# A change to a kernel

A Trainium2 kernel in raw Bass. Each change is traced through the code before it is run; then its result is given, and at the end why.

## The inputs

From the reference program:

~~~python
kernel_name = 'mk_decoder_postln_d2_seqx_r8_729a65'
~~~

The reference program's inputs, by name, type and shape:

~~~text
x: float32 [4, 256, 256]
itok_BxS_13_99985: int32 [4, 256]
ctx_2048: float32 [4, 256, 256]
itok_BxS_0_1023: int32 [4, 256]
L0_attn_Wq: float32 [256, 256]
L0_attn_Wk: float32 [256, 256]
L0_attn_Wv: float32 [256, 256]
L0_attn_Wo: float32 [256, 256]
L0_ffn_U: float32 [8, 256, 64]
L0_ffn_V: float32 [8, 64, 256]
L0_ffn_W1: float32 [256, 256]
L0_ffn_b1: float32 [256]
L0_ffn_W2: float32 [256, 8]
L0_ffn_b2: float32 [8]
L1_attn_proj_in_w: float32 [256, 256]
L1_attn_proj_in_b: float32 [256]
L1_attn_proj_out_w: float32 [256, 256]
L1_attn_proj_out_b: float32 [256]
L1_attn_A: float32 [256, 16]
L1_attn_B_w: float32 [16, 256]
L1_attn_C_w: float32 [256, 16]
L1_attn_D_param: float32 [256]
L1_xattn_W_kvc: float32 [256, 64]
L1_xattn_W_dq: float32 [256, 96]
L1_xattn_W_uq: float32 [96, 2048]
L1_xattn_W_qr: float32 [96, 1024]
L1_xattn_W_uk: float32 [64, 2048]
L1_xattn_W_kr: float32 [64, 64]
L1_xattn_W_uv: float32 [64, 2048]
L1_xattn_W_o: float32 [2048, 256]
L1_ffn_gate_w: float32 [16, 256]
L1_ffn_w_gate: float32 [16, 176, 256]
L1_ffn_w_up: float32 [16, 176, 256]
L1_ffn_w_down: float32 [16, 256, 176]
~~~

## The kernel

This version passes the check below. Parts that the changes do not touch are left out, as marked.

~~~python
def build(nc, d, out):
    import numpy as np
    from concourse import mybir
    from contextlib import ExitStack
    f32, f32r, bf16 = mybir.dt.float32, mybir.dt.float32r, mybir.dt.bfloat16
    i32, u16 = mybir.dt.int32, mybir.dt.uint16
    ALU = mybir.AluOpType
    ACT = mybir.ActivationFunctionType
    AX = mybir.AxisListType.X
    B, S, D = 4, 256, 256
    P = 128
    T = B * S
    NT = T // P
    DC = D // P
    HALF = 512
    NH = 16
    NPAIR = NH // 2
    PAD = 32
    HD0 = 16
    EPS = 1e-5
    QC, KVC = 96, 64
    MLA_SCALE = float((128 + 64) ** -0.5)
    ST = 16
# ... lines 24 to 28 left out
    NEG = -float(np.frombuffer(np.uint32(np.float32(1e30).view(np.uint32) & 0xFFFF0000).tobytes(), np.float32)[0])
    LATQ = 5
    KROPE = (3, 0, 1, 2)
    LAG = {"a4_": 4}
    RING = {"a4_": 5}
# ... lines 34 to 39 left out
    with ctx:
        def sb(name, shape, dt=f32):
            return ctx.enter_context(nc.sbuf_tensor(name, shape, dt))
        sems = {}
        def sem(name):
            if name not in sems:
                sems[name] = ctx.enter_context(nc.semaphore(name))
            return sems[name]
        x_tok = sb("x_tok", [P, NT, D])
        xT = sb("xT", [P, DC, T])
        A = sb("A", [P, 16384])
        parts = sb("parts", [P, 10752], f32r)
        C = sb("C", [P, 8192])
# ... lines 53 to 55 left out
        ident = sb("ident", [P, P])
        ident_b = sb("ident_b", [P, P], bf16)
        qk_fold = sb("qk_fold", [QC, NPAIR, P])
        vo_fold = sb("vo_fold", [P, NPAIR, D])
        neg_max = sb("neg_max", [P, 6, 2])
        row_sum = sb("row_sum", [P, 6, 2])
        row_rec = sb("row_rec", [P, 6, 2])
        stats = sb("stats", [P, NT, 6])
        meanvar = sb("meanvar", [P, NT, 2])
        veps = sb("veps", [P, NT])
        rstd = sb("rstd", [P, NT])
        minus_half = sb("minus_half", [P, NT])
        vecs = sb("vecs", [P, 8, 2])
        rows = sb("rows", [1, 8 + 256 + 128])
# ... lines 70 to 76 stand in the diff
        piecesT = sb("piecesT", [48, T], bf16)
        sel_e = sb("sel_e", [48, P], bf16)
        rope = sb("rope", [P, 2, 2, HD0])
        seg_i = sb("seg_i", [P, NT], i32)
        seg_f = sb("seg_f", [P, NT])
        top8 = sb("top8", [P, NT, 8])
        psum = ctx.enter_context(nc.psum_tensor("psum", [P, 8, 512], f32))
        bank = [psum[:, i, :] for i in range(8)]
        def view(t, at, shape, dt=None):
            n = 1
            for k in shape[1:]:
                n *= k
            v = t[0:shape[0], at:at + n]
            if len(shape) == 3:
                v = v.rearrange("p (a b) -> p a b", a=shape[1])
            if len(shape) == 4:
                v = v.rearrange("p (a b c) -> p a b c", a=shape[1], b=shape[2])
            return v
        ctx_flat = ctxT[:, :, :, :].rearrange("p b c t -> p (b c t)")
        mask_m = ctx_flat[:, 0:1024].bitcast(bf16).rearrange("p (i k) -> p i k", i=NT)
# ... lines 97 to 99 left out
        distance = ctx_flat[:, 1664:1920]
# ... lines 101 to 116 left out
        vT = view(C, 5888, [P, DC, 512])
        uw = view(C, 6912, [P, 4, D])
        causal = sb("causal", [P, P])
        causal_b = sb("causal_b", [P, P], bf16)
        w_uqT = view(A, 8192, [P, NH, QC])
        w_ukT = view(A, 9728, [P, NH, KVC])
        w_uvT = view(A, 10752, [P, NH, KVC])
        w_o = view(A, 11776, [P, NH, D])
        row_copy = view(C, 0, [P, 2, 512])
        tid_f = view(C, 3584, [P, T])
        emask = [view(C, 1024 + 512 * e, [P, 512]).bitcast(bf16) for e in range(E0)]
        tid_i = tid_f.bitcast(i32)
        lt_tmp = view(C, 4608, [P, 512]).bitcast(bf16)
        free_T = probsT[:, :, :, :, :].rearrange("p a b c d -> p (a b c d)")
# ... lines 131 to 137 stand in the diff
        bc_s = view(A, 2048, [P, 2, HALF])
# ... lines 139 to 149 stand in the diff
        keys_b = view(C, 1024, [P, T])
        kv_tok = view(C, 2048, [P, NT, KVC])
        wqr_raw = view(C, 3584, [QC, NPAIR, P])
        wqr_swp = view(C, 4608, [QC, NPAIR, P])
        w_dq = view(C, 5632, [P, DC, QC])
        w_kvc = view(C, 5824, [P, DC, P])
        w_kr = view(C, 6080, [KVC, 2, P])
        tab_kc = view(C, 6336, [P, S])
        tab_ks = view(C, 6592, [P, S])
        iota4 = view(C, 6848, [P, 256])
        ropes = view(C, 7104, [P, 2, 512])
# ... lines 161 to 180 left out
        def bc(ap, n, dim=1):
            v = ap.unsqueeze(dim)
            shape = list(v.shape)
            shape[dim] = n
            return v.broadcast_to(shape)
# ... lines 186 to 198 left out
        def scan_unit(n):
            return n // 4 % 4, n // 16, n % 4
        SCAN_UNITS = 2 * ST
        def scale_tokens(eng, n, tiles, scale_op, done):
            q, half, j = scan_unit(n)
            if n % 16 == 0:
                eng.wait_ge(sem("s_delta"), half + 1)
                eng.wait_ge(sem("x_p"), 2 * (half + 1))
            if n >= 4:
                eng.wait_ge(sem("s_uT"), 2 * (n - 3))
            for i in tiles:
                at = ST * (4 * half + i) + 4 * q + j
                last = scale_op(scaled[:, n % 4, i, :], x_p[:, 4 * half + i, :], small[:, 3, at:at + 1])
            last.then_inc(sem(done), 1)
        AT_ONCE = {"a4_": 1}
# ... lines 214 to 218 left out
        def copy_probs(eng, n, v, causal_keys, copy, which):
            g, kcs = v // 2, 1 + v % 2 if causal_keys else 2
            G = g // AT_ONCE[n]
            eng.wait_ge(sem(n + "tr"), v + 1)
            if G >= 2:
                eng.wait_ge(sem(n + "av"), G - 1)
            src = bank[2 + v % 2][:, 0:kcs * 256].rearrange("p (k j q) -> p k j q", k=kcs, j=2)
            copy(pT_slot(n, g)[:, 0:kcs, :, (v % 2) * P:(v % 2 + 1) * P], src
                 ).then_inc(sem(n + "pT" + which), 1)
        def group_at(n, step):
            G, r = divmod(step, 2 * AT_ONCE[n])
# ... lines 230 to 253 left out
        def _(sp):
            def load(name, dst, src=None):
                sp.dma_start(dst, d[name] if src is None else src).then_inc(sem(GROUP[name]), 16)
            def load_x(k, cols):
                sp.dma_start(xT[:, :, cols], d["xT"][:, :, cols]).then_inc(sem(f"ld_xT{k}"), 16)
# ... lines 259 to 314 left out
        def _(pe):
            mm = pe.matmul
            def product3(o, left, right, first, last):
                for n, (l, r) in enumerate(((0, 0), (1, 0), (0, 1))):
                    ins = mm(o, left[l], right[r], start=first and n == 0, stop=last and n == 2,
                             skip_group_check=True)
# ... lines 321 to 346 left out
            def attention(n, scores, apply, causal_keys, ring, filler=None):
                U = 2 * B * NPAIR
                for u in range(U + LAG[n] + 2 + 2 * AT_ONCE[n]):
# ... lines 350 to 366 left out
                    G = group_at(n, u - LAG[n] - 1 - 2 * AT_ONCE[n])
                    if G is not None:
                        pe.wait_ge(sem(n + "pTa"), AT_ONCE[n] * (G + 1))
                        pe.wait_ge(sem(n + "pTd"), AT_ONCE[n] * (G + 1))
                        if G >= 2:
                            pe.wait_ge(sem(n + "oT"), G - 1)
                        apply(G, bank[(4, 6)[G % 2]]).then_inc(sem(n + "av"), 1)
            def turn(i):
# ... lines 375 to 377 left out
                for w in range(2):
                    for c in range(4):
                        at = NH * PAD * w + c * P
# ... lines 381 to 402 left out
            def row_scores(o, qt):
# ... lines 404 to 411 left out
                for g in range(4):
                    diagonal = psum[:, g, 0:2 * keys].rearrange("p (c k) -> p c k", c=2)[:, :, qt * P:keys]
                    last = mm(diagonal, ident_b[:, :], bc(causal_b[:, :], 2), start=False, stop=True,
                              skip_group_check=True)
# ... lines 416 to 434 left out
            def apply0(o):
                b, c0 = oct_at(o)
                pe.wait_ge(sem("a0_cut"), 2 * (o + 1))
                for cc in range(2):
                    for kt in range(2):
                        probs_of = expT0[o % 2] if kt == 0 else expT1[o % 2]
                        queries = (2 - kt) * P
                        for g in range(4):
                            at = (2 * g + cc) * queries
# ... lines 444 to 553 left out
            def mixing(k):
# ... lines 555 to 558 left out
                for i in range(4):
                    for j in range(2):
                        at = 8 * (4 * half + i) + 2 * c + j
# ... lines 562 to 565 left out
            def fold(f):
# ... lines 567 to 569 left out
                for p in range(4 * f, 4 * f + 4) if f < 2 else range(2 * f - 4, 2 * f - 2):
                    for j in range(2):
                        h = 2 * p + j
                        if f < 2:
                            at = (p % 4) * P + (1 - j) * KVC
# ... lines 575 to 602 left out
            def out2(i, o):
                pe.wait_ge(sem("f_vx"), 4 * (i // 4 + 1))
                pe.wait_ge(sem("f_bc_s"), 8)
                for c in range(4):
                    last = mm(o, vxa[:, c, i * P:(i + 1) * P], uw[:, c, :], start=(c == 0), stop=(c == 3))
                return last
            close(2, out2)
            loaded(pe, "pinT", "wBT", "Cw2", "poutT")
# ... lines 611 to 613 left out
                    proj(bank[4 * half + c][:, :], pinT, c * P, half).then_inc(sem("s_xp"), 1)
            def step_sizes(half):
                pe.wait_ge(sem("s_xpT"), 2 * (half + 1))
                o = bank[(2, 7)[half]]
# ... lines 618 to 628 stand in the diff
                        for c in range(DC):
                            last = pe.transpose(o[:, (2 * i + c) * P:(2 * i + c + 1) * P],
                                                xpT[:, c, at:at + P], ident[:, :])
                    last.then_inc(sem("s_xp_t"), 1)
            def transposes3(n):
                for name in ("s_scaled_a", "s_scaled_p"):
                    pe.wait_ge(sem(name), n + 1)
                for c in range(DC):
# ... lines 637 to 639 left out
                    for i in range(4):
                        last = pe.transpose(bank[m % 4][:, i * P:(i + 1) * P],
                                            scaled[:, n % 4, i, c * P:(c + 1) * P], ident[:, :])
                    last.then_inc(sem("s_uT"), 1)
            def state_sums(G):
                q, half = G % 4, G // 4
# ... lines 646 to 659 stand in the diff
                    last = mm(out3_bank(i), xpT[:, c, i * P:(i + 1) * P], poutT[:, c, :],
                              start=(c == 0), stop=(c == DC - 1))
                return last
            def key_latents(half):
                for c in range(DC):
                    last = mm(bank[4 + half][:, :], w_kvc[:, c, :],
                              ctxT[:, 2 * half:2 * half + 2, c, :], start=(c == 0), stop=(c == DC - 1))
                last.then_inc(sem("k_lat"), 1)
            def latents_by_token():
                pe.wait_ge(sem("k_latT"), 4)
                for i in range(NT):
                    last = pe.transpose(bank[4][:, KVC * i:KVC * i + KVC], keys_b[0:KVC, i * P:(i + 1) * P],
                                        ident[0:KVC, 0:KVC])
# ... lines 673 to 688 left out
            def query_pair(n):
                rhs = [qc_parts[:, r, n // NPAIR * S:(n // NPAIR + 1) * S] for r in range(2)]
# ... lines 691 to 697 left out
                product3(rope[:, 0:S], left(wqr_raw_parts), rhs, True, True)
                product3(rope[:, S:2 * S], left(wqr_swp_parts), rhs, True, True).then_inc(sem("q_rope"), 1)
                product3(lat[:, 0:S], left(qk_parts), rhs, True, True).then_inc(sem("q_l"), 1)
            in_proj(0)
            step_sizes(0)
            pe.wait_ge(sem("s_xpT"), 2)
# ... lines 704 to 710 stand in the diff
                if n % 4 == 1 and n > 4:
# ... lines 712 to 732 stand in the diff
                    key_ropes(1, 1)
                if n == 18:
                    pe.wait_ge(sem("kr_out"), 4)
                    outputs(0)
# ... lines 737 to 774 left out
            def scores4(u, o):
# ... lines 776 to 780 left out
                for j in range(2):
                    last = mm(o3[:, j, :], qm[:, query_slot(NPAIR * b + p) + j, qt * P:(qt + 1) * P],
                              (keys_a, keys_b)[j][:, b * S:(b + 1) * S], start=True, stop=True,
                              skip_group_check=True)
                return last
            def apply4(g, o):
                b = g // 8
                for kc in range(2):
                    for j in range(2):
                        last = mm(o[KVC * j:KVC * j + KVC, 0:S], kv_tok[:, 2 * b + kc, :],
                                  probsT[:, g % 2, kc, j, :], start=(kc == 0), stop=(kc == 1),
                                  skip_group_check=True)
                return last
            pe.wait_ge(sem("s_scan"), 2 * SCAN_UNITS - 2)
# ... lines 795 to 797 left out
            pe.wait_ge(sem("a4_oT"), B * NPAIR)
# ... lines 799 to 805 left out
            def gate_up(k):
# ... lines 807 to 812 left out
                for w, name in enumerate(("m_g", "m_u")):
                    if k == 1 and w == 1:
                        pe.wait_ge(sem("m_sub"), 1)
                    for dc in range(DC):
                        at = (DC * w + dc) * P
# ... lines 818 to 862 left out
        def _(dve):
            tt, ts, stt, cp = dve.tensor_tensor, dve.tensor_scalar, dve.scalar_tensor_tensor, dve.tensor_copy
            chain = [0]
            def link(ins):
                chain[0] += 1
                ins.then_inc(sem("dve_chain"), 1)
                dve.wait_ge(sem("dve_chain"), chain[0])
# ... lines 870 to 881 left out
            def normalise(k, i):
                dve.wait_ge(sem("ln_v"), 8 * k + i + 1)
                dve.wait_ge(sem("ln_rstd"), 2 * k + i // 4 + 1)
                ts(x_tok[:, i, :], x_tok[:, i, :], meanvar[:, i, 0:1], rstd[:, i:i + 1],
                   ALU.subtract, ALU.mult).then_inc(sem("ln_x"), 1)
# ... lines 887 to 900 left out
            def softmax_small(n, lg, w, e_row):
# ... lines 902 to 904 left out
                tt(sh(0), lg, bc(col, w, 2), ALU.add).then_inc(sem(n + "sub"), 1)
# ... lines 906 to 947 left out
            def low_part0(i):
                dve.wait_ge(sem("operand_hi"), i + 1)
                name, whole, both = SPLIT0[i]
                tt(both[:, 1], whole, both[:, 0].bitcast(f32), ALU.subtract).then_inc(sem("operand_lo"), 1)
# ... lines 952 to 969 left out
            for i in range(2, NT):
                rotate(i)
                if i == 2:
                    loaded(dve, "ident")
                    cp(ident_b[:, :], ident[:, :]).then_inc(sem("const_b"), 1)
                    cp(causal_b[:, :], causal[:, :]).then_inc(sem("const_b"), 1)
            def expert_masks(step):
# ... lines 977 to 979 left out
                elif step == 1:
                    ts(emask[0], tid_f, float(PER_EXPERT), None, ALU.is_lt).then_inc(sem("emask"), 1)
                elif step in (2, 4):
                    link(ts(lt_tmp, tid_f, float(PER_EXPERT * (step // 2 + 1)), None, ALU.is_lt))
                elif step in (3, 5):
                    e = step // 2
                    stt(emask[e], tid_f, float(PER_EXPERT * e), lt_tmp, ALU.is_ge, ALU.mult).then_inc(sem("emask"), 1)
                    dve.wait_ge(sem("emask"), e + 1)
                elif step == 6:
                    ts(emask[3], tid_f, float(PER_EXPERT * 3), None, ALU.is_ge).then_inc(sem("emask"), 1)
# ... lines 990 to 999 left out
            def queries_with_maxima(o):
                b, c0 = oct_at(o)
                dve.wait_ge(sem("a0_qm"), o + 1)
                cp(qT[:, c0:c0 + 2, b * S:(b + 1) * S], psum[:, 4:6, S:2 * S]).then_inc(sem("a0_qmT"), 1)
            def heads_out(o):
                b, c0 = oct_at(o)
                cp(oT[:, c0:c0 + 2, b * S:(b + 1) * S], psum[:, 6:8, S:2 * S]).then_inc(sem("a0_oT"), 1)
# ... lines 1007 to 1029 left out
            for k in range(16):
                half = k // 8
                dve.wait_ge(sem("r_silu"), k + 1)
                tt(hid0[:, k % 8, half * HALF:(half + 1) * HALF], silu0[:, k % 4, :], bank[k % 4][:, :],
                   ALU.mult).then_inc(sem("r_mul"), 1)
# ... lines 1035 to 1038 left out
            for k in range(8):
                c, half = k % 4, k // 4
                dve.wait_ge(sem("f_v"), k + 1)
                dve.wait_ge(sem("f_bc_s"), k + 1)
                tt(vxa[:, c, half * HALF:(half + 1) * HALF], bc_s[:, k % 2, :], bank[(2 + k) % 4][:, :],
# ... lines 1044 to 1071 stand in the diff
                residual(3, i, 2.0, out3_bank)
            def query_low(half):
                hh = slice(half * HALF, (half + 1) * HALF)
                dve.wait_ge(sem("operand_hi"), QC_AT + half + 1)
                tt(qc_parts[:, 1, hh], latent_bank(half)[0:QC, :], qc_parts[:, 0, hh].bitcast(f32), ALU.subtract
                   ).then_inc(sem("operand_lo"), 1)
            def rotate_pair(n):
# ... lines 1079 to 1082 left out
                tt(ropes[:, n % 2, 0:S], rope[:, 0:S], tab_qc, ALU.mult)
                tt(ropes[:, n % 2, S:2 * S], rope[:, S:2 * S], tab_qs, ALU.mult).then_inc(sem("q_mul"), 1)
            for w in range(2):
                dve.wait_ge(sem("s_xp_t"), w + 1)
# ... lines 1087 to 1096 stand in the diff
                if m == 41:
                    residual3(0)
                    residual3(1)
                if m == 43:
# ... lines 1101 to 1103 left out
                    for i in range(4):
                        normalise(3, i)
                if m == 57:
                    query_low(0)
# ... lines 1108 to 1113 stand in the diff
                if u == 1:
                    merge(1)
                if u in (2, 3):
                    for i in (2 * u, 2 * u + 1):
                        residual3(i)
                if u == 5:
                    for i in range(4, NT):
# ... lines 1121 to 1129 stand in the diff
            link(softmax_small("m_", bank[3][:, 0:128].rearrange("p (i w) -> p i w", w=16), 16, 3))
            sc3 = small[:, 3, :].rearrange("p (i w) -> p i w", w=16)
            r3 = lambda r: small[:, r, :].rearrange("p (i w) -> p i w", w=16)
            for i in range(NT):
                last = dve.max(top8[:, i, :], sc3[:, i, :])
            link(last)
            thr = top8[:, :, TOPK - 1].unsqueeze(2).broadcast_to([P, NT, NE])
            link(tt(r3(4), sc3, thr, ALU.is_gt))
            link(tt(r3(5), sc3, thr, ALU.is_equal))
            link(dve.tensor_reduce(small[:, 11, 24:32], r3(4), axis=AX, op=ALU.add))
            loaded(dve, "reset")
            link(dve.tensor_tensor_scan(small[:, 6, :], reset[:, :], small[:, 5, :], 0.0, ALU.mult, ALU.add))
            link(tt(r3(7), r3(6), bc(small[:, 11, 24:32], NE, 2), ALU.add))
            link(stt(small[:, 8, :], small[:, 7, :], float(TOPK), small[:, 5, :], ALU.is_le, ALU.mult))
# ... lines 1144 to 1146 left out
            def low_part(k):
                dve.wait_ge(sem("m_hi"), k + 1)
                tt(hid_parts[:, k % HID, 1, :], hid1[:, k % 2, :], hid_parts[:, k % HID, 0, :].bitcast(f32),
                   ALU.subtract).then_inc(sem("m_lo"), 1)
# ... lines 1151 to 1176 left out
            for i in range(NT):
                dve.wait_ge(sem("ln_v"), 40 + i + 1)
                dve.wait_ge(sem("ln_rstd"), 10 + i // 4 + 1)
                ts(x_tok[:, i, :], x_tok[:, i, :], meanvar[:, i, 0:1], rstd[:, i:i + 1],
                   ALU.subtract, ALU.mult).then_inc(sem("ln_x"), 1)
        @block.scalar
        def _(act):
            af = act.activation
            def ln_out(k, half):
                for q in (2 * half, 2 * half + 1):
# ... lines 1187 to 1189 left out
                    af(dst, src, ACT.Copy).then_inc(sem("ln_xT"), 1)
            def attention(n, causal_keys, ring, out_of, extra=None):
                U = 2 * B * NPAIR
                for u in range(U + LAG[n] + 3 + 2 * AT_ONCE[n]):
# ... lines 1194 to 1196 left out
                    if u < U:
# ... lines 1198 to 1202 left out
                        for j in range(2):
                            slot = probs_slot(n, u)[:, j, 0:keys]
                            scores = bank[ring[u % len(ring)]][:, j * 256:j * 256 + keys] if causal_keys else slot
                            last = af(slot, scores, ACT.Exp,
                                      bias=neg_max[:, u % RING[n], j:j + 1],
                                      accum_out=row_sum[:, u % RING[n], j:j + 1])
                        last.then_inc(sem(n + "exp"), 1)
                    G = group_at(n, u - LAG[n] - 2 - 2 * AT_ONCE[n])
                    if G is not None:
                        act.wait_ge(sem(n + "av"), G + 1)
                        dst, src = out_of(G)
                        af(dst, src, ACT.Copy).then_inc(sem(n + "oT"), 1)
                    if extra:
                        extra(u)
            for name, whole, both in SPLIT0:
# ... lines 1218 to 1221 left out
                af(both[:, 0], whole, ACT.Copy).then_inc(sem("operand_hi"), 1)
# ... lines 1223 to 1228 left out
            for i in range(NT):
# ... lines 1230 to 1236 left out
                if i == 3:
                    loaded(act, "decay")
                    af(decay[:, :, :], decay[:, :, :], ACT.Sigmoid).then_inc(sem("decayed"), 1)
                    act.wait_ge(sem("decayed"), 1)
                    af(veps[:, 0:1], decay[:, 0, 0:1], ACT.Exp)
            def half_of_rows(o):
                act.wait_ge(sem("a0_s1"), o + 1)
                af(row_copy, psum[:, 2:4, :], ACT.Copy).then_inc(sem("a0_half"), 1)
# ... lines 1245 to 1250 left out
            for o in range(OCTS):
# ... lines 1252 to 1254 left out
                for pair in (1, 0):
                    exponentials(expT0, o, 2 * S, pair).then_inc(sem("a0_exp0"), 1)
                act.wait_ge(sem("a0_k1"), o + 1)
                exponentials(expT1, o, S, 1).then_inc(sem("a0_exp1"), 1)
                if o + 1 < OCTS:
                    act.wait_ge(sem("a0_qmT"), o + 2)
                exponentials(expT1, o, S, 0).then_inc(sem("a0_exp1"), 1)
# ... lines 1262 to 1275 left out
            for k in range(4):
# ... lines 1277 to 1280 left out
                af(h1T[:, c, half * HALF:(half + 1) * HALF], bank[c][:, :], ACT.Relu,
                   bias=vecs[:, 0, c:c + 1]).then_inc(sem("f_hT"), 1)
            act.wait_ge(sem("f_sub"), 1)
            af(small[:, 1, 0:64], small[:, 0, 0:64], ACT.Exp).then_inc(sem("f_e"), 1)
            for f in range(6):
                act.wait_ge(sem("fold"), f + 1)
                o = bank[6 + f % 2]
                if f < 2:
                    af(qk_fold[:, 4 * f:4 * f + 4, :], o[0:QC, :].rearrange("p (a b) -> p a b", a=4),
                       ACT.Copy, scale=MLA_SCALE).then_inc(sem("fold_out"), 1)
                else:
                    af(vo_fold[:, 2 * f - 4:2 * f - 2, :], o[:, :].rearrange("p (a b) -> p a b", a=2),
                       ACT.Copy).then_inc(sem("fold_out"), 1)
            for k in range(8):
                act.wait_ge(sem("f_bc"), k + 1)
                if k >= 2:
# ... lines 1297 to 1323 stand in the diff
                act.wait_ge(sem("k_lat"), half + 1)
                af(keys_b[0:64, hh], bank[4 + half][0:64, :], ACT.Copy).then_inc(sem("k_latT"), 1)
                af(keys_a[64:128, hh], bank[4 + half][64:128, :], ACT.Copy).then_inc(sem("k_latT"), 1)
            def ropes_out(half, r):
                act.wait_ge(sem("k_rope"), 2 * half + r + 1)
                if half:
                    act.wait_ge(sem("k_add"), 2)
                af(ropes[:, r, :], bank[5 - r][:, :], ACT.Copy).then_inc(sem("kr_out"), 1)
            def query_high(half):
# ... lines 1333 to 1338 stand in the diff
                act.wait_ge(sem("q_l"), n + 1)
                af(qm[0:64, at + 1, :], lat[0:64, 0:S], ACT.Copy)
                af(qm[64:128, at, :], lat[64:128, 0:S], ACT.Copy).then_inc(sem("q_lat"), 1)
# ... lines 1342 to 1369 stand in the diff
                    ropes_out(1, 1)
                if n == 18:
                    sums_out(0)
                if n == 27:
                    ln_out(3, 0)
                if n == 20:
                    af(small[:, 0, 0:1], small[:, 1, 0:1], ACT.Exp)
                if n == 28:
# ... lines 1378 to 1383 stand in the diff
            def latent_next(u):
                if u in QUERIES_AT:
                    latent_pair(QUERIES_AT[u])
                if u == TURNS_AT:
# ... lines 1388 to 1390 left out
            def out_of4(g):
                b, p = g // 8, g % 8
                return om[:, p, b * S:(b + 1) * S], bank[(4, 6)[g % 2]][:, 0:S]
            attention("a4_", False, (0, 1), out_of4, latent_next)
            for half in range(2):
# ... lines 1396 to 1398 left out
                af(x_parts[:, 0, :, hh], xT[:, :, hh], ACT.Copy).then_inc(sem("operand_hi"), 1)
            act.wait_ge(sem("m_sub"), 1)
            af(small[:, 1, :], small[:, 0, :], ACT.Exp).then_inc(sem("m_e"), 1)
# ... lines 1402 to 1406 left out
            def high_part(k):
# ... lines 1408 to 1410 left out
                af(hid_parts[:, k % HID, 0, :], hid1[:, k % 2, :], ACT.Copy).then_inc(sem("m_hi"), 1)
# ... lines 1412 to 1426 left out
        def _(pool):
            step = [0]
            def link(ins):
                step[0] += 1
                ins.then_inc(sem("pool_chain"), 1)
                pool.wait_ge(sem("pool_chain"), step[0])
# ... lines 1433 to 1456 left out
            for i in range(NT):
                pool.wait_ge(sem("rope_read"), i + 1)
                straight, swapped = (t.rearrange("p (h w) -> p h w", w=HD0) for t in turned[i % 2])
                pool.tensor_tensor(heads[:, i, :, 0:HD0], straight, swapped, ALU.add).then_inc(sem("roped"), 1)
            for o in range(OCTS):
                for name, exps, queries in (("a0_exp0", expT0, S), ("a0_exp1", expT1, P)):
# ... lines 1463 to 1468 left out
            for k in range(16):
                half, e = k // 8, k // 2 % 4
                hh = slice(half * HALF, (half + 1) * HALF)
                pool.wait_ge(sem("r_mul"), k + 1)
                pool.tensor_tensor(hid0[:, k % 8, hh], hid0[:, k % 8, hh], emask[e][:, hh], ALU.mult
# ... lines 1474 to 1488 stand in the diff
            def rotate_keys(half):
                pool.wait_ge(sem("kr_out"), 2 * half + 2)
                for r in range(2):
                    raw_r = ropes[:, r, :].rearrange("p (b s) -> p b s", b=2)
                    last = pool.tensor_tensor(raw_r, raw_r, bc((tab_kc, tab_ks)[r], 2), ALU.mult)
                link(last)
                hh = slice(half * HALF, (half + 1) * HALF)
                pool.tensor_tensor(keys_a[0:64, hh], ropes[0:64, 0, :], ropes[0:64, 1, :], ALU.add
                                   ).then_inc(sem("k_add"), 1)
                pool.wait_ge(sem("k_add"), 2 * half + 1)
# ... lines 1499 to 1504 stand in the diff
                pool.tensor_scalar(mask_m[:, i, :], distance, 16.0, NEG, ALU.is_gt, ALU.mult).then_inc(sem("mask"), 1)
                pool.wait_ge(sem("mask"), i + 1)
            def add_pair(n):
                at = query_slot(n)
                pool.wait_ge(sem("q_mul"), n + 1)
                link(pool.tensor_tensor(qm[0:64, at, :], ropes[0:64, n % 2, 0:S],
                                        ropes[0:64, n % 2, S:2 * S], ALU.add))
                pool.tensor_tensor(qm[64:128, at + 1, :], ropes[64:128, n % 2, 0:S],
# ... lines 1513 to 1526 stand in the diff
                    both_parts(wqr_raw_parts, wqr_raw).then_inc(sem("q_split"), 1)
                if n == 19:
                    rotate_keys(1)
                if n == 22:
# ... lines 1531 to 1542 stand in the diff
                if u in QUERIES_AT:
                    if u:
                        pool.wait_ge(sem("a4_norm"), u)
                    add_pair(QUERIES_AT[u])
# ... lines 1547 to 1551 left out
            def split_weights(c):
                w = raw[c % RAW]
                pool.wait_ge(sem(f"ld_raw{c % RAW}"), 16 * (c // RAW + 1))
                for words, both, r in ((slice(0, GU), gu_parts, c % 2),
# ... lines 1556 to 1565 left out
            for half in range(2):
# ... lines 1567 to 1569 left out
                pool.tensor_tensor(x_parts[:, 1, :, hh], xT[:, :, hh], x_parts[:, 0, :, hh].bitcast(f32),
                                   ALU.subtract).then_inc(sem("operand_lo"), 1)
# ... lines 1572 to 1574 left out
def laid_out(x):
# ... lines 1576 to 1579 left out
    def chunks(w):
        return w.reshape(-1, 128, w.shape[-1]).transpose(1, 0, 2)
# ... lines 1582 to 1598 left out
    o["w_uvT"] = a["L1_xattn_W_uv"].reshape(64, 16, 128).transpose(2, 1, 0)
    o["w_o"] = a["L1_xattn_W_o"].reshape(16, 128, 256).transpose(1, 0, 2)
    o["ctxT"] = a["ctx_2048"].transpose(2, 0, 1).reshape(2, 128, 4, 256).transpose(1, 2, 0, 3)
    o["w1"] = chunks(a["L0_ffn_W1"])
    o["vT"] = chunks(a["L0_ffn_V"].reshape(512, 256).T)
    o["uw"] = chunks(a["L0_ffn_U"].transpose(0, 2, 1).reshape(512, 256))
    o["w2s"] = chunks(a["L0_ffn_W2"])
    vecs = np.zeros((128, 8, 2), f)
    vecs[:, 0] = a["L0_ffn_b1"].reshape(2, 128).T
    vecs[:, 1] = a["L1_attn_proj_in_b"].reshape(2, 128).T
    vecs[:, 2] = a["L1_attn_D_param"].reshape(2, 128).T
    o["vecs"] = vecs
    o["rows"] = np.concatenate([a["L0_ffn_b2"], a["L1_attn_proj_out_b"], np.ones(128, f)])[None]
# ... lines 1612 to 1622 stand in the diff
    r = np.arange(64)
    swp = (r + 32) % 64
    wqr = a["L1_xattn_W_qr"].reshape(96, 16, 64)
    o["wqr_raw"] = wqr.reshape(96, 8, 128)
    o["wqr_swp"] = wqr[:, :, swp].reshape(96, 8, 128)
    o["w_dq"] = chunks(a["L1_xattn_W_dq"])
    o["w_kvc"] = chunks(np.tile(a["L1_xattn_W_kvc"], (1, 2)))
    kr = a["L1_xattn_W_kr"]
    o["w_kr"] = np.stack([np.tile(kr, (1, 2)), np.tile(kr[:, swp], (1, 2))], axis=1)
    inv = (1.0 / 10000.0 ** (np.arange(32, dtype=f) / 32)).astype(f)
    ang = np.arange(256, dtype=f)[:, None] * inv
    c, s = np.cos(ang).T.astype(f), np.sin(ang).T.astype(f)
    o["tab_kc"] = np.concatenate([c, c, c, c])
    o["tab_ks"] = np.concatenate([-s, s, -s, s])
    scale = f(192 ** -0.5)
    o["tab_qc"] = o["tab_kc"] * scale
    o["tab_qs"] = o["tab_ks"] * scale
    o["iota4"] = np.tile(np.arange(256, dtype=f) + 4, (128, 1))
# ... lines 1641 to 1660 left out
~~~

## The check

Each version is built for the chip and then run in the instruction-level simulator with its race detector on. The run must end, and the outputs must be finite and agree with the reference within bounds. A version can fail by a data race, a semaphore race, a deadlock, NaN or inf, wrong values, a read of memory that it has not written, or a refusal by the build. The simulator fills memory that was never written with NaN and refuses most reads of bytes that still belong to an earlier tile. The race detector takes semaphore waits and drains, with what follows from them, as order. Queue order serves between TensorE's matmuls and transposes, except in the row-tile case below; on another engine it does not order a compute instruction's write after an earlier compute instruction's read, whatever the distance. It also counts as data races, when nothing orders them, two engines on one PSUM bank and 32-partition quadrant, reads included; two matmuls from different row tiles of one tiling mode into one bank and quadrant; and two Pool instructions in which different Q7 cores both read or both write the same 16 partitions, the cores being counted from each operand's start partition. A wait on an engine's compute instruction covers its earlier compute instructions. Most reads of SBUF or PSUM bytes last written under another tensor's name are refused, padding included.

## Change 1, to the kernel above

~~~diff
--- before.py
+++ after.py
@@ -70,7 +70,8 @@
         small = sb("small", [P, 12, 128])
         small_b = sb("small_b", [P, 128], bf16)
         decay = sb("decay", [P, DC, ST])
-        wBT = sb("wBT", [P, DC, ST])
+        wBT = sb("wBT", [P, DC, ST + 1])
+        decay2 = sb("decay2", [P, DC, ST])
         wgateT = sb("wgateT", [P, DC, NE])
         w2s = sb("w2s", [P, DC, 8])
         pieces = sb("pieces", [P, NT, 48])
@@ -131,7 +132,7 @@
         free_P = probs[:, :, :, :].rearrange("p a b c -> p (a b c)")
         pinT = view(free_T, 0, [P, DC, D])
         poutT = view(free_T, 512, [P, DC, D])
-        Cw2 = view(free_T, 1024, [P, DC, P])
+        Cw2 = view(free_T, 1024, [P, 2 * DC, P])
         hid0 = view(A, 0, [P, 8, T])
         silu0 = probs[:, 0:4].rearrange("p r a b -> p r (a b)")
         h1T = view(A, 0, [P, DC, T])
@@ -139,11 +140,15 @@
         vxa = view(A, 4096, [P, 4, T])
         xpT = view(A, 0, [P, DC, T])
         x_p = view(A, 2048, [P, NT, D])
-        hs = view(A, 4096, [P, 2 * DC * 4, 2 * S]).rearrange("p (h c j) t -> p h c j t", h=2, c=DC)
+        PAIRS = S // 2
+        hs_flat = view(A, 4096, [P, 2 * DC * 4 * 2, PAIRS + 1])
+        hs = hs_flat.rearrange("p (h c j b) t -> p h c j b t", h=2, c=DC, j=4)
         scaled = view(A, 12288, [P, 4, 1024]).rearrange("p r (i d) -> p r i d", i=4)
-        zT = [view(free_P, 0, [P, HALF]), view(C, 3584, [P, HALF])]
+        zT = [view(t, at, [P, 2 * (PAIRS + 1)]).rearrange("p (b t) -> p b t", b=2) for t, at in ((free_P, 0), (C, 3584))]
         half_bias = view(free_P, 1024, [P, D])
-        zsel = view(C, 2560, [P, 4, 32])
+        fresh = view(free_P, 1280, [P, NT, 32])
+        even_u = view(free_P, 1536, [P, 4, 2 * PAIRS])
+        zsel = view(C, 2560, [P, DC * ST, 32]).rearrange("p (c s) w -> p c s w", c=DC)
         qm = view(A, 8192, [P, 2 * NH, S])
         om = view(A, 0, [P, NPAIR, T])
         keys_a = view(C, 0, [P, T])
@@ -618,11 +623,11 @@
                 for i in range(4):
                     at = (4 * half + i) * P
                     for c in range(DC):
-                        last = mm(o[:, ST * i:ST * (i + 1)], xpT[:, c, at:at + P], wBT[:, c, :],
+                        last = mm(o[:, (ST + 1) * i:(ST + 1) * (i + 1)], xpT[:, c, at:at + P], wBT[:, c, :],
                                   start=(c == 0), stop=(c == DC - 1))
                 last.then_inc(sem("s_pre"), 1)
-            def tokens_back(half):
-                for w in range(2):
+            def tokens_back(half, which=None):
+                for w in range(2) if which is None else (which,):
                     o = bank[((3, 0), (4, 5))[half][w]]
                     for i in range(2):
                         at = (4 * half + 2 * w + i) * P
@@ -646,14 +651,25 @@
                 pe.wait_ge(sem("s_scan"), 8 * (G + 1))
                 for c in range(DC):
                     for j in range(4):
-                        last = mm(bank[6 + half][32 * j:32 * j + 32, :], zsel[:, q, :], hs[:, G % 2, c, j, :],
+                        last = mm(bank[6 + half][32 * j:32 * j + 32, 0:2 * (PAIRS + 1)], zsel[:, c, 4 * q + j, :],
+                                  hs[:, G % 2, c, j].rearrange("p b t -> p (b t)"),
                                   start=(q == 0 and c == 0), stop=(q == 3 and c == 1), skip_group_check=True)
                 last.then_inc(sem("s_z"), 1)
+            def fresh_sums(half):
+                pe.wait_ge(sem("s_fresh"), half + 1)
+                even = ident[:, :].rearrange("p (k r) -> p r k", r=2)[:, 0, :]
+                for i in range(4):
+                    at = (PAIRS + 1) * (i // 2) + P // 2 * (i % 2)
+                    mm(bank[6 + half][0:32, at:at + P // 2], fresh[:, 4 * half + i, :], even,
+                       start=False, stop=False, skip_group_check=True)
             def outputs(half):
                 pe.wait_ge(sem("s_zT"), half + 1)
                 for c in range(DC):
                     o = bank[(4, 2)[half] + c]
-                    mm(o[:, :], Cw2[:, c, :], zT[half], start=True, stop=True).then_inc(sem("s_y"), 1)
+                    for r in range(2):
+                        last = mm(o[:, r * S:(r + 1) * S], Cw2[:, DC * r + c, :], zT[half][:, :, r:r + PAIRS],
+                                  start=True, stop=True, skip_group_check=True)
+                    last.then_inc(sem("s_y"), 1)
             def out3(i, o):
                 pe.wait_ge(sem("s_yT"), 2 * (i // 4 + 1))
                 for c in range(DC):
@@ -704,7 +720,7 @@
             tokens_back(0)
             ln_transposes(2, 1)
             in_proj(1)
-            pe.wait_ge(sem("s_soft"), 1)
+            pe.wait_ge(sem("s_fresh"), 1)
             pe.wait_ge(sem("x_p"), 2)
             for n in range(SCAN_UNITS):
                 transposes3(n)
@@ -712,21 +728,24 @@
                     if n == 5:
                         pe.wait_ge(sem("zsel"), 1)
                     state_sums(n // 4 - 1)
-                if n == 1:
+                if n == 2:
                     step_sizes(1)
-                    tokens_back(1)
-                if n == 3:
+                if n in (3, 4):
+                    tokens_back(1, n - 3)
+                if n == 6:
                     loaded(pe, "w_kvc", "w_kr", "w_dq")
                     pe.wait_ge(sem("x_p"), 4)
                     key_latents(0)
-                if n == 4:
+                if n == 7:
                     key_latents(1)
-                if n == 6:
+                if n == 9:
                     latents_by_token()
-                if n == 7:
+                if n == 10:
                     key_ropes(0, 0)
-                if n == 8:
+                if n == 11:
                     key_ropes(0, 1)
+                if n in (9, 25):
+                    fresh_sums(n // 16)
                 if n == 14:
                     key_ropes(1, 0)
                 if n == 15:
@@ -1044,28 +1063,44 @@
                    ALU.mult).then_inc(sem("f_vx"), 1)
             norm(2, 1.0, fin_bank)
             dve.wait_ge(sem("decayed"), 1)
+            tt(decay2[:, :, :], decay[:, :, :], decay[:, :, :], ALU.mult).then_inc(sem("decayed2"), 1)
+            dve.wait_ge(sem("decayed2"), 1)
             def step_done(half):
                 cols = slice(64 * half, 64 * (half + 1))
                 dve.wait_ge(sem("s_soft"), half + 1)
                 tt(small[:, 3, cols], small[:, 2, cols], small[:, 1, cols], ALU.add).then_inc(sem("s_delta"), 1)
+                dve.wait_ge(sem("s_delta"), half + 1)
+                if half == 0:
+                    dve.wait_ge(sem("zsel"), 1)
+                x_sum = bank[(2, 7)[half]][:, 0:4 * (ST + 1)].rearrange("p (i w) -> p i w", i=4)[:, :, ST]
+                tt(fresh[:, 4 * half:4 * half + 4, 8:8 + ST], small[:, 3, cols].rearrange("p (i w) -> p i w", i=4),
+                   bc(x_sum, ST, 2), ALU.mult).then_inc(sem("s_fresh"), 1)
+            def combine(m):
+                n, c = m // 2, m % 2
+                q, half, j = scan_unit(n)
+                dve.wait_ge(sem("s_even"), m + 1)
+                u = bank[m % 4][:, :].rearrange("p (k r) -> p r k", r=2)
+                stt(u[:, 1, :], even_u[:, m % 4, :], decay[:, c, 4 * q + j:4 * q + j + 1], u[:, 1, :], ALU.mult, ALU.add
+                    ).then_inc(sem("s_comb"), 1)
             def scan(m):
                 n, c = m // 2, m % 2
                 q, half, j = scan_unit(n)
                 G = n // 4
                 if G >= 2 and n % 4 == 0 and c == 0:
                     dve.wait_ge(sem("s_z"), G - 1)
-                dve.wait_ge(sem("s_uT"), m + 1)
+                dve.wait_ge(sem("s_comb"), m + 1)
                 for b in range(2):
-                    at = slice(b * S, (b + 1) * S)
+                    u = bank[m % 4][:, b * S:(b + 1) * S].rearrange("p (k r) -> p r k", r=2)
                     last = dve.tensor_tensor_scan(
-                        hs[:, G % 2, c, j, at], decay[:, c, 4 * q + j:4 * q + j + 1].broadcast_to([P, S]),
-                        bank[m % 4][:, at], 0.0, ALU.mult, ALU.add)
+                        hs[:, G % 2, c, j, b, 1:PAIRS + 1],
+                        decay2[:, c, 4 * q + j:4 * q + j + 1].broadcast_to([P, PAIRS]), u[:, 1, :],
+                        0.0, ALU.mult, ALU.add)
                 last.then_inc(sem("s_scan"), 1)
             def merge(half):
                 for c in range(DC):
                     dve.wait_ge(sem("s_y"), 2 * half + c + 1)
-                    x = xpT[:, c, half * HALF:(half + 1) * HALF]
-                    y = bank[(4, 2)[half] + c][:, :]
+                    x = xpT[:, c, half * HALF:(half + 1) * HALF].rearrange("p (b k r) -> p r b k", b=2, r=2)
+                    y = bank[(4, 2)[half] + c][:, :].rearrange("p (r b k) -> p r b k", r=2, b=2)
                     stt(x, x, vecs[:, 2, c:c + 1], y, ALU.mult, ALU.add).then_inc(sem("s_yT"), 1)
             def residual3(i):
                 dve.wait_ge(sem("x_bias"), i + 1)
@@ -1087,10 +1122,13 @@
                 cp(x_p[:, 2 * w:2 * w + 2, :], bank[(3, 0)[w]][:, :].rearrange("p (i d) -> p i d", i=2)
                    ).then_inc(sem("x_p"), 1)
             step_done(0)
+            combine(0)
             for m in range(2 * SCAN_UNITS):
                 n = m // 2
+                if m + 1 < 2 * SCAN_UNITS:
+                    combine(m + 1)
                 scan(m)
-                if m == 13:
+                if m == 29:
                     step_done(1)
                 if m == 37:
                     merge(0)
@@ -1108,6 +1146,11 @@
                     loaded(dve, "tab_qc", "tab_qs")
                 if m in (60, 62):
                     rotate_pair((m - 60) // 2)
+            def window_mask(i):
+                link(ts(distance, iota4, seg_f[:, i:i + 1], None, ALU.subtract))
+                link(tt(distance, distance, distance, ALU.mult))
+                ts(mask_m[:, i, :], distance, 16.0, NEG, ALU.is_gt, ALU.mult).then_inc(sem("mask"), 1)
+                dve.wait_ge(sem("mask"), i + 1)
             def rotate_next(u):
                 if u in QUERIES_AT:
                     rotate_pair(QUERIES_AT[u])
@@ -1121,9 +1164,11 @@
                         normalise(3, i)
                 if u == LATENTS_AT:
                     query_low(1)
+                if u % 16 in (10, 12) and 16 <= u < 16 * (B - 1):
+                    window_mask(2 * (u // 16) + 2 + u % 16 // 12)
             rotate_pair(2)
             rotate_pair(3)
-            dve.wait_ge(sem("mask"), NT)
+            dve.wait_ge(sem("mask"), 4)
             attention("a4_", False, (0, 1), rotate_next)
             norm(4, 1.0, fin_bank)
             dve.wait_ge(sem("m_lg"), 1)
@@ -1297,27 +1342,29 @@
                     act.wait_ge(sem("f_vx"), k - 1)
                 af(bc_s[:, k % 2, :], bank[6 + k % 2][:, :], ACT.Copy).then_inc(sem("f_bc_s"), 1)
             ln_out(2, 0)
-            def projected(half):
-                for c in range(DC):
+            def projected(half, chunks=range(DC)):
+                for c in chunks:
                     act.wait_ge(sem("s_xp"), 2 * half + c + 1)
                     af(xpT[:, c, half * HALF:(half + 1) * HALF], bank[4 * half + c][:, :], ACT.Identity,
                        bias=vecs[:, 1, c:c + 1]).then_inc(sem("s_xpT"), 1)
-            def softplus(half):
+            def softplus(half, part=None):
                 cols = slice(64 * half, 64 * (half + 1))
                 three = lambda r: small[:, r, cols].rearrange("p (i w) -> p i w", i=4)
-                act.wait_ge(sem("s_pre"), half + 1)
-                pre = bank[(2, 7)[half]][:, 0:4 * ST].rearrange("p (i w) -> p i w", i=4)
-                af(three(0), pre, ACT.Abs).then_inc(sem("s_sp"), 1)
-                af(three(2), pre, ACT.Relu)
-                act.wait_ge(sem("s_sp"), 2 * half + 1)
-                af(small[:, 0, cols], small[:, 0, cols], ACT.Exp, scale=-1.0).then_inc(sem("s_sp"), 1)
-                act.wait_ge(sem("s_sp"), 2 * half + 2)
-                af(small[:, 1, cols], small[:, 0, cols], ACT.Ln, bias=1.0).then_inc(sem("s_soft"), 1)
+                if part != 1:
+                    act.wait_ge(sem("s_pre"), half + 1)
+                    pre = bank[(2, 7)[half]][:, 0:4 * (ST + 1)].rearrange("p (i w) -> p i w", i=4)[:, :, 0:ST]
+                    af(three(0), pre, ACT.Abs).then_inc(sem("s_sp"), 1)
+                    af(three(2), pre, ACT.Relu)
+                    act.wait_ge(sem("s_sp"), 2 * half + 1)
+                    af(small[:, 0, cols], small[:, 0, cols], ACT.Exp, scale=-1.0).then_inc(sem("s_sp"), 1)
+                if part != 0:
+                    act.wait_ge(sem("s_sp"), 2 * half + 2)
+                    af(small[:, 1, cols], small[:, 0, cols], ACT.Ln, bias=1.0).then_inc(sem("s_soft"), 1)
             def sums_out(half):
                 act.wait_ge(sem("s_z"), 4 * (half + 1))
                 if half:
                     act.wait_ge(sem("q_split"), 2)
-                af(zT[half], bank[6 + half][:, :], ACT.Copy
+                af(zT[half], bank[6 + half][:, 0:2 * (PAIRS + 1)].rearrange("p (b t) -> p b t", b=2), ACT.Copy
                    ).then_inc(sem("s_zT"), 1)
             def latents_out(half):
                 hh = slice(half * HALF, (half + 1) * HALF)
@@ -1333,6 +1380,12 @@
                 act.wait_ge(sem("qc"), half + 1)
                 af(qc_parts[:, 0, half * HALF:(half + 1) * HALF], latent_bank(half)[0:QC, :], ACT.Copy
                    ).then_inc(sem("operand_hi"), 1)
+            def even_out(m):
+                act.wait_ge(sem("s_uT"), m + 1)
+                if m >= 4:
+                    act.wait_ge(sem("s_comb"), m - 3)
+                af(even_u[:, m % 4, :], bank[m % 4][:, :].rearrange("p (k r) -> p r k", r=2)[:, 0, :], ACT.Copy
+                   ).then_inc(sem("s_even"), 1)
             def latent_pair(n):
                 lat = q_banks(n)[1]
                 at = query_slot(n)
@@ -1342,28 +1395,31 @@
             projected(0)
             ln_out(2, 1)
             softplus(0)
+            def scale_next(n):
+                scale_tokens(act, n, (0, 1)[0:2 - n % 2], lambda o, i, a: af(o, i, ACT.Copy, scale=a), "s_scaled_a")
+            scale_next(0)
             for n in range(SCAN_UNITS):
-                scale_tokens(act, n, (0, 1), lambda o, i, a: af(o, i, ACT.Copy, scale=a), "s_scaled_a")
-                if n == 1:
-                    projected(1)
-                if n == 2:
-                    for w in range(2):
-                        act.wait_ge(sem("s_xp_t"), 3 + w)
-                        af(x_p[:, 4 + 2 * w:6 + 2 * w, :], bank[4 + w][:, :].rearrange("p (i d) -> p i d", i=2),
-                           ACT.Copy).then_inc(sem("x_p"), 1)
-                if n == 3:
-                    softplus(1)
-                if n == 4:
-                    latents_out(0)
-                if n == 5:
-                    latents_out(1)
-                if n == 7:
+                if n + 1 < SCAN_UNITS:
+                    scale_next(n + 1)
+                if n:
+                    even_out(2 * n - 2)
+                    even_out(2 * n - 1)
+                if n in (0, 1):
+                    projected(1, (n,))
+                if n in (4, 5):
+                    w = n - 4
+                    act.wait_ge(sem("s_xp_t"), 3 + w)
+                    af(x_p[:, 4 + 2 * w:6 + 2 * w, :], bank[4 + w][:, :].rearrange("p (i d) -> p i d", i=2),
+                       ACT.Copy).then_inc(sem("x_p"), 1)
+                if n in (7, 8):
+                    latents_out(n - 7)
+                if n == 10:
                     act.wait_ge(sem("k_tok"), 1)
                     af(kv_tok, bank[4][:, :].rearrange("p (i c) -> p i c", i=NT), ACT.Copy).then_inc(sem("k_tokT"), 1)
-                if n == 8:
-                    ropes_out(0, 0)
-                if n == 9:
-                    ropes_out(0, 1)
+                if n in (11, 12):
+                    ropes_out(0, n - 11)
+                if n in (13, 14):
+                    softplus(1, n - 13)
                 if n == 15:
                     ropes_out(1, 0)
                 if n == 16:
@@ -1378,6 +1434,8 @@
                     query_high(0)
                 if n >= 30:
                     latent_pair(n - 30)
+            even_out(2 * SCAN_UNITS - 2)
+            even_out(2 * SCAN_UNITS - 1)
             latent_pair(2)
             latent_pair(3)
             sums_out(1)
@@ -1474,15 +1532,18 @@
                                    ).then_inc(sem("r_hid"), 1)
             rstd_of(1)
             link(pool.memset(zsel, 0.0))
+            pool.wait_ge(sem("decayed"), 1)
             for q in range(4):
-                last = pool.memset(zsel[:, q, q:q + 1], 1.0)
-            last.then_inc(sem("zsel"), 1)
+                pool.memset(zsel[:, :, 4 * q:4 * q + 4, q], 1.0)
+                pool.tensor_copy(zsel[:, :, 4 * q:4 * q + 4, 4 + q], decay[:, :, 4 * q:4 * q + 4])
+            pool.memset(fresh, 0.0).then_inc(sem("zsel"), 1)
             def both_parts(parts_of, w):
                 link(pool.tensor_copy(parts_of[:, 0], w))
                 return pool.tensor_tensor(parts_of[:, 1], w, parts_of[:, 0].bitcast(f32), ALU.subtract)
             pool.wait_ge(sem("fold_out"), 2)
             both_parts(qk_parts, qk_fold[:, :, :]).then_inc(sem("q_split"), 1)
             rstd_of(2)
+            pool.memset(hs_flat[:, :, 0], 0.0).then_inc(sem("hs_zero"), 1)
             def biased(i):
                 pool.wait_ge(sem("ln_t"), 8 + i // 2 + 1)
                 pool.tensor_tensor(x_tok[:, i, :], x_tok[:, i, :], half_bias, ALU.add).then_inc(sem("x_bias"), 1)
@@ -1499,6 +1560,7 @@
                 pool.tensor_tensor(keys_b[64:128, hh], ropes[64:128, 0, :], ropes[64:128, 1, :], ALU.add
                                    ).then_inc(sem("k_add"), 1)
                 pool.wait_ge(sem("k_add"), 2 * half + 2)
+            MASKS_AT = (10, 15, 16, 26)
             def window_mask(i):
                 link(pool.tensor_scalar(distance, iota4, seg_f[:, i:i + 1], 1.0, ALU.subtract, ALU.mult))
                 link(pool.tensor_tensor(distance, distance, distance, ALU.mult))
@@ -1513,14 +1575,14 @@
                                    ropes[64:128, n % 2, S:2 * S], ALU.add).then_inc(sem("q_add"), 1)
                 pool.wait_ge(sem("q_add"), n + 1)
             for n in range(SCAN_UNITS):
-                scale_tokens(pool, n, (2, 3), lambda o, i, a: pool.tensor_scalar(o, i, a, 1.0, ALU.mult, ALU.mult),
+                scale_tokens(pool, n, (2, 3) if n % 2 == 0 else (1, 2, 3), lambda o, i, a: pool.tensor_scalar(o, i, a, 1.0, ALU.mult, ALU.mult),
                              "s_scaled_p")
                 if n == 2:
                     loaded(pool, "half_bias")
                     link(pool.tensor_scalar(half_bias, half_bias, 0.5, 1.0, ALU.mult, ALU.mult))
                 if 2 <= n < 10:
                     biased(n - 2)
-                if n == 12:
+                if n == 13:
                     loaded(pool, "tab_kc", "tab_ks")
                     rotate_keys(0)
                 if n == 18:
@@ -1531,12 +1593,12 @@
                     both_parts(wqr_swp_parts, wqr_swp).then_inc(sem("q_split"), 1)
                 if n == 24:
                     rstd_of(3, (0,))
-                if n == 7:
+                if n == 10:
                     loaded(pool, "iota4", "seg")
                     link(pool.tensor_copy(seg_f[:, :], seg_i[:, :]))
                     pool.wait_ge(sem("k_tok"), 1)
-                if n % 2 and 7 <= n < 7 + 2 * NT:
-                    window_mask((n - 7) // 2)
+                if n in MASKS_AT:
+                    window_mask(MASKS_AT.index(n))
                 if n == 31:
                     add_pair(0)
             def add_next(u):
@@ -1612,11 +1674,14 @@
     o["decay"] = chunks(a["L1_attn_A"])
     o["pinT"] = chunks(a["L1_attn_proj_in_w"].T)
     o["poutT"] = chunks(a["L1_attn_proj_out_w"].T)
-    o["wBT"] = chunks(a["L1_attn_B_w"].T)
+    o["wBT"] = chunks(np.concatenate([a["L1_attn_B_w"].T, np.ones((256, 1), f)], axis=1))
     o["half_bias"] = a["L1_attn_proj_out_b"]
-    cw = np.zeros((4, 32, 256), f)
-    cw[:, :4] = a["L1_attn_C_w"].T.reshape(4, 4, 256).transpose(1, 0, 2)
-    o["Cw2"] = cw.reshape(128, 2, 128)
+    cw = np.zeros((2, 4, 32, 256), f)
+    by_row = a["L1_attn_C_w"].T.reshape(4, 4, 256).transpose(1, 0, 2)
+    cw[1, :, :4] = by_row
+    cw[0, :, 4:8] = by_row
+    cw[0, 0, 8:24] = a["L1_attn_C_w"].T
+    o["Cw2"] = cw.reshape(2, 128, 2, 128).transpose(1, 0, 2, 3).reshape(128, 4, 128)
     o["sel_e"] = np.tile(np.repeat(np.eye(16, dtype=f), 8, axis=1), (3, 1)).astype(np.uint16) * np.uint16(0x3F80)
     o["seg"] = a["itok_BxS_0_1023"].reshape(8, 128).T.astype(np.int32)
     o["wgateT"] = chunks(a["L1_ffn_gate_w"].T)
~~~

### Trace

1. Hunks in order.
 - `wBT` gains a ones column and `decay2` is new.
 - `Cw2` doubles.
 - `hs` becomes 32 rows of 129 words at A 4096. `zT` becomes 258 words. `fresh` is free_P 1280..1536, `even_u` is 1536..2560, `zsel` is C 2560..3584.
 - `step_sizes` uses 17 columns per tile. `tokens_back` can do one half of its work.
 - `state_sums` takes 258 columns. `fresh_sums` adds into bank 6+half. `outputs` runs per parity.
 - PE waits `s_fresh` instead of `s_soft`, and the loop positions of PE work move.
 - DVE gains `decay2`, the `fresh` product, `combine`, a scan over pairs, a DVE `window_mask`, and `step_done(1)` moves from m == 13 to m == 29.
 - ScalarE splits `projected` and `softplus`, gains `even_out`, and issues `scale_next` one unit ahead.
 - Pool fills `zsel`, `fresh` and column 0 of `hs`, takes a third tile on odd n, and masks at four positions.
 - Host packing of `wBT` and `Cw2` follows.

2. Zeroing. `pool.memset(fresh, 0.0).then_inc(sem("zsel"), 1)` comes after the `zsel` writes, so zsel ≥ 1 covers all of them. The first memset of `zsel` is linked before the ones and the decay copies. DVE waits zsel before writing `fresh[..., 8:24]`, which closes that pair.
 Nobody printed waits on `hs_zero`. Does column 0 of `hs` race with `state_sums`? The memset precedes Pool's `scale_tokens`, and `transposes3` on PE waits `s_scaled_p`; a wait on a Pool instruction covers its earlier ones. Ordered.

3. Bank 2, first half. `step_sizes(0)` writes it, ScalarE reads it up to `s_soft` 1, and DVE reads `x_sum` after that and increments `s_fresh`. PE now waits `s_fresh` ≥ 1 before the loop whose transposes reuse banks 0..3. No collision there.

4. Operands of `combine`. `even_u` is SBUF and `u[:, 1, :]` is the only PSUM tensor input; the PSUM page allows at most one on VectorE. The output is fp32 PSUM. Legal. DVE waits `s_even` m+1 and the scan waits `s_comb` m+1, so the ScalarE read, the DVE write and the DVE read of a bank follow one another.

5. Split of scaling. For odd n ScalarE does `(0, 1)[0:1]`, tile 0, and Pool does 1, 2, 3; for even n it is 0, 1 and 2, 3. Every tile is covered once. `scaled[n % 4]` reuse waits `s_uT` 2(n-3) on both engines.

6. First trips of the new pipeline. ScalarE: `scale_next(0)`; then n=0: `scale_next(1)`, `projected(1, (0,))`; n=1: `scale_next(2)`, `even_out(0)`, `even_out(1)`, `projected(1, (1,))`. PE at n=0 and 1 needs scaled units 0 and 1, which come. DVE: `combine(0)`, then m=0: `combine(1)`, `scan(0)`. The waits s_even 1 and 2 are met in ScalarE's iteration 1. PE at n=2 needs `s_xpT` 4, met after iteration 1. This start moves.

7. A middle trip. At ScalarE n=4, `even_out(6)` waits s_uT 7 (PE unit 3) and s_comb 3; both arrive. Then it waits `s_xp_t` 3, from PE n=3. `latents_out(0)` at n=7 needs PE n=6; `k_tok` at n=10 needs PE n=9; `ropes_out(0, 0)` at n=11 needs what PE issues at n=10. In each the PE work lies no later than units already scaled. `softplus(1, 0)` at n=13 and `softplus(1, 1)` at n=14 give s_soft = 2.

8. Crossing into the second half. Who raises `s_delta` to 2, and who needs it first? `scan_unit(16)` is q=0, half=1, j=0, and `scale_tokens` has `if n % 16 == 0:` then `eng.wait_ge(sem("s_delta"), half + 1)`, so unit 16 needs s_delta ≥ 2. On ScalarE unit 16 is issued by `scale_next(n + 1)` in iteration n=15, ahead of that iteration's `even_out(28)` and `even_out(29)`.

9. The supplier: DVE runs `combine(m + 1)`, `scan(m)`, then `if m == 29: step_done(1)`. Before reaching it, DVE must pass `combine(28)` at m=27, `combine(29)` at m=28 and `combine(30)` at m=29. `combine(28)` does `dve.wait_ge(sem("s_even"), 29)`.

10. Count of `s_even`. Iteration n adds entries 2n-2 and 2n-1. After n=14 entries 0..27 exist, so s_even = 28. The 29th comes from `even_out(28)`, in iteration 15 behind `scale_next(16)`. Thus ScalarE stands at s_delta ≥ 2 with s_delta = 1, and DVE stands at s_even ≥ 29 with s_even = 28. Each waits for an instruction later in the other's queue.

11. Is there another source? `s_delta` is incremented in the printed code only in `step_done`, called as `step_done(0)` and at m == 29. `s_even` is incremented only in `even_out`, only on ScalarE. The pages describe ScalarE and VectorE queues as strict FIFO, so neither can pass its blocked wait. Pool also stops at unit 16 on the same s_delta, and PE then stops for lack of scaled units. The cycle holds on every schedule.

12. Remaining places. `hs` ends at A 4096 + 32·129 = 8224, 32 words into `qm` and `w_uqT` at 8192. For `w_uqT`, the Pool wait `fold_out` ≥ 2 comes before Pool's `scale_tokens`, which the scans that write `hs` depend on, so the reading folds are done. For `qm`, the early `latent_pair` and `add_pair` writes start at n=30 and 31, before `state_sums(7)` has read the last row of `hs`; `query_slot` is left out, so an overlap cannot be decided. It would lie after unit 15 in any case.
 Bank 7: DVE's `x_sum` read precedes scan 30, and `state_sums(4)` waits s_scan 40, so that is ordered. `fresh_sums` follows a `start` matmul over the same 258 columns of its bank, so it adds.

13. Weighing. The certain fault is the cycle between ScalarE's `scale_next(16)` and DVE's `combine(28)`, reached on every schedule about half way through the scan. The possible `hs`/`qm` overlap is later and rests on an unseen line. No earlier fault was found in the printed lines. The forecast is a run that stops with ScalarE, DVE, Pool and PE all waiting.

Verdict before the run: it deadlocks (chance of passing: 3 in 100).

### Result

The version deadlocked.

~~~text
DeadlockException: Deadlock detected!
simulate(): machine quiescent with 25 timeline(s) still parked — deadlock:
  core 0 I-1747: parked on SemWait { wait: SyncWait { sync_type: semaphore, id: 178, ant_name: Some("s_scan"), wait_mode: sem_ge_imm, wait_value: Some(28), wait_reg: None }, receive_overhead_ns: 29 }
  core 0 I-5262: parked on SemWait { wait: SyncWait { sync_type: semaphore, id: 231, ant_name: Some("s_even"), wait_mode: sem_ge_imm, wait_value: Some(29), wait_reg: None }, receive_overhead_ns: 7 }
[cut]
~~~

## Trying a fix

Steps 8 to 11 found this fault. The `s_even` wait for 29 is DVE's `combine(28)`, stuck at 28. The `s_scan` wait for 28 fits PE's unit 15, likely in left-out wait lines, since DVE stopped after `scan(26)` with 27. `step_done(1)` must run before `combine(28)`, so by m == 26.

~~~diff
--- before.py
+++ after.py
@@ -1129,5 +1129,5 @@
                     combine(m + 1)
                 scan(m)
-                if m == 29:
+                if m == 26:
                     step_done(1)
                 if m == 37:
~~~

At m == 26 DVE has passed `combine(27)`, which needs `s_even` 28, reached in ScalarE iteration 14. `s_soft` 2 comes at the end of that iteration, which needs nothing from `scale_next(16)`. So `s_delta` reaches 2 and unit 16 starts. Bank 7 is read before `state_sums(4)` as before. The remaining risk is hidden: the last row of `hs` reaches 32 words into `qm`, and `query_slot` and later waits are left out. Chance of passing: 73 in 100.

The patched version passed the check.

The run confirms that the deadlock is gone and that no later fault shows in the simulator; the patched version was not run on a chip. The patch cures the fault and keeps every part of the change, with `step_done(1)` three scans earlier. Calling `even_out` before `scale_next` would not do alone, since `combine(30)` needs iteration 16. The pass shows no race or wrong value where `hs` reaches into `qm`, but where `query_slot` puts its slots is still not printed.

## Why change 1 failed

The rule is that a blocking wait holds everything behind it in its own queue, so a cycle of two waits, each ahead of the other's supplier, never ends where nothing else raises either count. It comes from the code's waits and from the strict FIFO that the Trainium skill's PSUM and TensorE pages give for ScalarE and VectorE. The old kernel scaled unit 16 only in iteration 16, had no `s_even` wait, and ran `step_done(1)` at m == 13.

On a chip. It would hang too.

The trace in hindsight. The verdict was right. Steps 8 to 10 decided it. Step 11 is false in "PE then stops for lack of scaled units": PE is parked on s_scan ≥ 28, likely still in unit 15, whose scaled tiles do not depend on the cycle. The wait itself is not printed; it likely stands in the left-out lines of `transposes3`. Step 12's `hs`/`qm` doubt rested on the left-out `query_slot`. The failing run does not reach it; the patched version keeps that layout and passed, which settles it for the checker only.

To carry over. When one engine's producer is moved a unit ahead and another engine's loop looks ahead too, recount at the boundary unit whether at least one of the two suppliers stands before the blocking wait in its own queue; one is enough to break the cycle, as `step_done(1)` ahead of `combine(28)` does here.
